# A change to a kernel

A Trainium2 kernel in raw Bass. Each change is traced through the code before it is run; then its result is given, and at the end why.

## The inputs

From the reference program:

~~~python
kernel_name = 'mk_sandwich_d1_jaxref_r8_5f1181'
~~~

The reference program's inputs, by name, type and shape:

~~~text
L0_attn_x: float32 [4, 512, 256]
L0_attn_Wq: float32 [256, 256]
L0_attn_Wk: float32 [256, 256]
L0_attn_Wv: float32 [256, 256]
L0_attn_Wo: float32 [256, 256]
L0_ffn_positions: int32 [2, 128]
L0_ffn_ln1_w: float32 [256]
L0_ffn_ln2_w: float32 [256]
L0_ffn_q_w: float32 [3072, 256]
L0_ffn_kv_w: float32 [4160, 256]
L0_ffn_o_w: float32 [256, 2048]
L0_ffn_gate_w: float32 [16, 256]
L0_ffn_w1: float32 [16, 352, 256]
L0_ffn_w2: float32 [16, 256, 176]
L0_ffn_sh_gu_w: float32 [704, 256]
L0_ffn_sh_down_w: float32 [256, 352]
~~~

## The kernel

This version passes the check below. Parts that the changes do not touch are left out, as marked.

~~~python
from contextlib import ExitStack
import concourse.bass as bass
from concourse import mybir
F32 = mybir.dt.float32
F32R = mybir.dt.float32r
BF16 = mybir.dt.bfloat16
ALU = mybir.AluOpType
ACT = mybir.ActivationFunctionType
AX = mybir.AxisListType
ds = bass.ds
P = 128
HI, LO = 0, 1
PARTS = ((HI, HI), (LO, HI), (HI, LO))
MASKED = -1e30
LN_EPS = 1e-5
RMS_EPS = 1e-6
def run_steps(eng, step, total, period, first, ahead):
    loops = (total - first - ahead) // period
    for k in range(first):
        step(0, k)
    with eng.Fori(0, loops) as it:
        for k in range(first, first + period):
# ... lines 23 to 34 stand in the diff
    T = B * TB // P
    TPB = TB // P
    H1, H2 = 16, 2 * qkvo2_d.shape[0]
    DH1 = D // H1
    GH = P // DH1
    G1 = B * H1 // GH
    E = gate_d.shape[2]
    EI = 176
    MG, _, MGC, _ = moe_d.shape
    TOPK = 4
# ... lines 45 to 52 left out
    ctx = ExitStack()
    with ctx:
        def sb(stack, name, shape, dt=F32):
            return stack.enter_context(nc.sbuf_tensor(name, shape, dt))
        def sem(name):
            return ctx.enter_context(nc.semaphore(name))
        bank = [ctx.enter_context(nc.psum_tensor(f"bank{i}", [P, 512], F32)) for i in range(8)]
        x_sb = sb(ctx, "x_sb", [P, T, D])
        hs = sb(ctx, "hs", [P, T, D])
        acc = sb(ctx, "acc", [P, C, B * TB])
        xT = sb(ctx, "xT", [P, 2, C, B * TB], F32R)
        ident = sb(ctx, "ident", [P, P])
        ident_b = sb(ctx, "ident_b", [P, P], BF16)
        mask_f = sb(ctx, "mask_f", [P, P])
# ... lines 67 to 73 stand in the diff
        raw_moe = sb(ctx, "raw_moe", [P, MGC, 3 * C * P])
        st6 = sb(ctx, "st6", [P, T, 6])
        sm = sb(ctx, "sm", [P, 12, T])
        v1 = hs[:, :, :].rearrange("p t d -> p (t d)").rearrange("p (g k n) -> p g k n", g=G1, k=TPB)
        oT1 = acc[:, :, :].rearrange("p c t -> p (c t)").rearrange("p (g t) -> p g t", g=G1)
        q1_hl = xT[:, :, :, :].rearrange("p a c t -> p (a c t)").rearrange("p (g a t) -> p g a t", g=G1, a=2)
# ... lines 80 to 83 left out
            xn2 = sb(last, "xn2", [P, T, D])
# ... lines 85 to 106 left out
        with ExitStack() as l3:
            moe_hl = sb(l3, "moe_hl", [P, MGC, 2, 3 * C * P], F32R)
            sel_c = sb(l3, "sel_c", [64, MGC, P], F32R)
            sel_f = sb(l3, "sel_f", [64, MG, MGC, P])
            wT = sb(l3, "wT", [64, B * TB], F32R)
            h_s = sb(l3, "h_s", [P, 2, TB])
            h_t = sb(l3, "h_t", [P, 2, TB])
# ... lines 114 to 121 stand in the diff
        chain = sem("chain")
        root_in = sem("root_in"); root = sem("root")
        sel_ok = sem("sel_ok")
        pool_met = sem("pool_met")
        ph1_xn = sem("ph1_xn"); ph1_tp = sem("ph1_tp"); ph1_xT = sem("ph1_xT"); ph1_mm = sem("ph1_mm")
        ph1_tlo = sem("ph1_tlo"); ph1_wh = sem("ph1_wh"); ph1_wl = sem("ph1_wl"); ph1_hi = sem("ph1_hi"); ph1_lo = sem("ph1_lo"); ph1_v = sem("ph1_v")
        a1_sel = sem("a1_sel"); a1_stk = sem("a1_stk"); a1_s = sem("a1_s"); a1_max = sem("a1_max")
        a1_exp = sem("a1_exp"); a1_rcp = sem("a1_rcp"); a1_norm = sem("a1_norm"); a1_t = sem("a1_t")
        a1_pta = sem("a1_pta"); a1_ptd = sem("a1_ptd"); a1_pv = sem("a1_pv"); a1_vpad = sem("a1_vpad")
        a1_zero = sem("a1_zero"); a1_o = sem("a1_o")
        m_y = sem("m_y"); m_nrm = sem("m_nrm"); m_u = sem("m_u"); m_x1 = sem("m_x1"); m_rms = sem("m_rms")
        m_xna = sem("m_xna"); m_xnd = sem("m_xnd"); m_hs = sem("m_hs"); m_tp = sem("m_tp"); m_hi = sem("m_hi"); m_lo = sem("m_lo")
        b_rawqkv = sem("b_rawqkv"); b_rawo = sem("b_rawo"); b_wqkv = sem("b_wqkv"); b_wo = sem("b_wo")
        b_qkv = sem("b_qkv"); b_hi = sem("b_hi"); b_lo = sem("b_lo"); b_s = sem("b_s"); b_max = sem("b_max")
        b_exp = sem("b_exp"); b_rcp = sem("b_rcp"); b_norm = sem("b_norm"); b_t = sem("b_t")
# ... lines 137 to 149 stand in the diff
        def meet(eng, i):
            eng.drain().then_inc(fence[i], 1)
            eng.wait_ge(fence[i], 5)
        S1_BANK, S1_COL = (0, 1, 2, 2), (0, 0, 0, 2 * P)
# ... lines 154 to 161 left out
        def pool_wait(pool, sem_, value):
            pool.wait_ge(sem_, value)
            if not isinstance(value, int):
                pool.sem_inc(pool_met, 1)
        def f32(ap):
            return ap.bitcast(F32)
        block = ctx.enter_context(nc.Block())
        PAIRS1 = GH // 2
        N1 = G1 * GH
        PER2 = 2 * B
# ... lines 172 to 178 stand in the diff
                sp.dma_start(x_sb[:, TPB * b:TPB * (b + 1), :],
                             x_d[b].rearrange("(j p) d -> p j d", p=P)).then_inc(x_in[b], 16)
                if b == 0:
                    sp.dma_start(qkv1[:, :, :], qkv1_d).then_inc(w1_in, 16)
            sp.dma_start(sel_raw[:, :], stack_d).then_inc(sel_in, 16)
            sp.dma_start(wo1[:, :, :], wo1_d).then_inc(wo1_in, 16)
            sp.dma_start(ln_w[:, :, :], ln_w_d).then_inc(small_in, 16)
            sp.dma_start(gate_raw[:, :, :], gate_d).then_inc(gate_in, 16)
            sp.dma_start(raw_qkv[:, :], qkvo2_d[0, :, 0:2 * WQKV2]).then_inc(b_rawqkv, 16)
# ... lines 188 to 191 left out
            with sp.Fori(1, H2 // 2) as h:
# ... lines 193 to 195 left out
                sp.wait_ge(b_wo, h * 1)
                sp.dma_start(raw_o[:, :], qkvo2_d[ds(h, 1), :, 2 * WQKV2:].rearrange("a p n -> p (a n)"))\
                    .then_inc(b_rawo, 16)
            meet(sp, 2)
            with sp.Fori(1, MG) as g:
                sp.wait_ge(e_split, g * MGC)
# ... lines 202 to 208 stand in the diff
        @block.gpsimd
        def _(pool):
            pool.memset(ident[:, :], 0.0).then_inc(const, 1)
            pool.memset(mask_f[:, :], 0.0).then_inc(const, 1)
            pool.wait_ge(const, 2)
            pool.affine_select(out=ident[:, :], in_=ident[:, :], compare_op=ALU.not_equal, fill=1.0, base=0,
                               pattern=[[-1, P]], channel_multiplier=1).then_inc(const, 1)
            pool.affine_select(out=mask_f[:, :], in_=mask_f[:, :], compare_op=ALU.is_ge, fill=MASKED, base=0,
                               pattern=[[-1, P]], channel_multiplier=1).then_inc(const, 1)
# ... lines 218 to 260 left out
            def step2(it, k):
# ... lines 262 to 265 left out
                if k % PER2 == PER2 - 1 and (not static or n + 1 < N2):
                    pair = it + (k + 1) // PER2
                    pool_wait(pool, b_rawqkv, pair * 16 + 16)
                    pool_wait(pool, b_qkv, n * 3 + 3)
                    split2(raw_qkv, w2_hl, pair * 2 + 1, b_wqkv)
                if k % PER2 == 1 and (not static or PER2 < n < N2):
                    pair = it + k // PER2
                    pool_wait(pool, b_rawo, pair * 16 + 16)
                    pool_wait(pool, b_e, (n - 1) * C)
# ... lines 275 to 302 stand in the diff
                if not static or n < NE:
# ... lines 304 to 316 stand in the diff
            def take_root(cols=slice(0, T)):
                roots[0] += 1
                act.wait_ge(root_in, roots[0])
                act.activation(sm[:, 5, cols], sm[:, 3, cols], ACT.Sqrt).then_inc(root, 1)
# ... lines 321 to 332 left out
            for b in range(B):
                for m in range(4):
                    dst, scale = (q1_hl, SCALE1) if m < 2 else (k1_hl, 1.0)
                    act.wait_ge(ph1_mm, b * 6 + (m + 1))
                    act.activation(dst[:, b * 2 + m % 2, HI, :], bank[2 + m][:, :], ACT.Copy, scale=scale)\
                       .then_inc(ph1_hi, 1)
                if b == 0:
                    act.wait_ge(sel_in, 16)
                    act.activation(sel[:, :], sel_raw[:, :], ACT.Copy).then_inc(sel_ok, 1)
                if b + 1 < B:
# ... lines 343 to 349 stand in the diff
                        ins = act.activation(
                            v1[:, b * 2 + c, 2 * i:2 * i + 2, :],
                            bank[6 + i][:, :].rearrange("p (j c n) -> p c j n", j=2, c=C)[:, c], ACT.Copy)
                    ins.then_inc(ph1_v, 1)
            meet(act, 0)
            def take_stack(m_par, count):
                for w in range(2):
                    act.wait_ge(a1_sel, count + w + 1)
# ... lines 358 to 404 left out
            def norm_half(b):
                for i in (TPB * b + 2, TPB * b + 3):
                    act.activation(mid_sb[:, i, :], x_sb[:, i, :], ACT.Identity, bias=sm[:, 7, i:i + 1],
                                   scale=sm[:, 9, i:i + 1]).then_inc(m_xna, 1)
            def take_xT(b):
                for c in range(C):
                    act.wait_ge(m_tp, b * C + c + 1)
                    act.activation(xT[:, HI, c, TB * b:TB * (b + 1)], bank[(b * C + c) % 4][:, :], ACT.Copy,
                                   scale=ln_w[:, 0, c:c + 1]).then_inc(m_hi, 1)
# ... lines 414 to 418 left out
            def step2(it, k):
# ... lines 420 to 440 left out
                if here:
                    for t in range(TPB):
# ... lines 443 to 446 left out
                        act.activation(p2[:, k % 2, POFF[qi]:POFF[qi + 1]], s2(t),
                                       ACT.Exp, bias=stat2[:, 0, k % 2, t:t + 1],
                                       accum_out=stat2[:, 1, k % 2, t:t + 1]).then_inc(b_exp, 1)
                    act.wait_ge(b_rcp, n + 1)
                    for t in range(TPB):
                        qi = TPB - 1 - t
                        pt = p2[:, k % 2, POFF[qi]:POFF[qi + 1]]
                        act.activation(pt, pt, ACT.Copy, scale=stat2[:, 2, k % 2, t:t + 1]).then_inc(b_norm, 1)
                if prev:
                    act.wait_ge(b_pv, n * TPB)
                    if not static or n >= 2:
                        act.wait_ge(b_e, (n - 1) * C)
# ... lines 459 to 490 stand in the diff
                act.activation(h_s[:, k % 2, :], bank[k % 2][:, :], ACT.Silu).then_inc(e_silu, 1)
                act.wait_ge(e_h, n + 1)
# ... lines 493 to 500 stand in the diff
            def link(*instructions):
                for ins in instructions:
                    ins.then_inc(chain, 1)
                links[0] += len(instructions)
                dve.wait_ge(chain, links[0])
            roots = [0]
            mean, rstd, dif, var, tmp, rt, sq = (sm[:, i, :] for i in (0, 1, 2, 3, 4, 5, 6))
            def rsqrt(dst, cols):
                roots[0] += 1
                dve.wait_ge(root, roots[0])
                link(dve.reciprocal(dst[:, cols], rt[:, cols]))
                link(dve.tensor_tensor(tmp[:, cols], dst[:, cols], dst[:, cols], ALU.mult))
                link(dve.tensor_tensor(tmp[:, cols], tmp[:, cols], var[:, cols], ALU.mult))
                link(dve.tensor_scalar(tmp[:, cols], tmp[:, cols], -0.5, 1.5, ALU.mult, ALU.add))
                link(dve.tensor_tensor(dst[:, cols], dst[:, cols], tmp[:, cols], ALU.mult))
            def row_stats(eps, square_mean=False, cols=slice(0, T)):
                mean_, dif_, var_, sq_, st = (a[:, cols] for a in (mean, dif, var, sq, st6))
                link(dve.tensor_tensor(mean_, st[:, :, 1], st[:, :, 4], ALU.add),
                     dve.tensor_tensor(dif_, st[:, :, 1], st[:, :, 4], ALU.subtract),
                     dve.tensor_tensor(var_, st[:, :, 2], st[:, :, 5], ALU.add))
                link(dve.tensor_tensor(dif_, dif_, dif_, ALU.mult),
                     dve.tensor_scalar(mean_, mean_, 0.5, None, ALU.mult))
                link(dve.scalar_tensor_tensor(var_, dif_, D / 4.0, var_, ALU.mult, ALU.add),
                     dve.tensor_tensor(sq_, mean_, mean_, ALU.mult))
                if square_mean:
                    link(dve.tensor_scalar(var_, var_, 1.0 / D, eps, ALU.mult, ALU.add))
                    dve.tensor_tensor(var_, var_, sq_, ALU.add).then_inc(root_in, 1)
                else:
                    dve.tensor_scalar(var_, var_, 1.0 / D, eps, ALU.mult, ALU.add).then_inc(root_in, 1)
                rsqrt(rstd, cols)
            def tile_stats(src):
                link(*[dve.bn_stats(st6[:, i, :], src[:, i, :]) for i in range(T)])
# ... lines 533 to 545 left out
            for b in range(B):
# ... lines 547 to 556 left out
                for m in range(4):
                    dst, scale = (q1_hl, SCALE1) if m < 2 else (k1_hl, 1.0)
                    dve.wait_ge(ph1_hi, b * 4 + (m + 1))
                    dve.scalar_tensor_tensor(dst[:, b * 2 + m % 2, LO, :], bank[2 + m][:, :], scale,
# ... lines 561 to 567 stand in the diff
                n = it * GH + k
                static = isinstance(n, int)
                softmax, values = not static or n < N1, not static or n >= 1
                def row_max(t):
# ... lines 572 to 635 left out
            def norm_half(b):
                for i in (TPB * b, TPB * b + 1):
                    dve.tensor_scalar(mid_sb[:, i, :], x_sb[:, i, :], mean[:, i:i + 1], rms_scale[:, i:i + 1],
                                      ALU.subtract, ALU.mult).then_inc(m_xnd, 1)
            def take_xT(b):
                for c in range(C):
                    dve.wait_ge(m_hi, b * C + c + 1)
                    cols = slice(TB * b, TB * (b + 1))
                    dve.scalar_tensor_tensor(xT[:, LO, c, cols], bank[(b * C + c) % 4][:, :], ln_w[:, 0, c:c + 1],
                                             f32(xT[:, HI, c, cols]), ALU.mult, ALU.subtract).then_inc(m_lo, 1)
# ... lines 646 to 650 left out
            def step2(it, k):
# ... lines 652 to 680 left out
                if here:
                    dve.wait_ge(b_exp, n * TPB + TPB)
                    dve.reciprocal(stat2[:, 2, k % 2, :], stat2[:, 1, k % 2, :]).then_inc(b_rcp, 1)
                if prev:
                    dve.wait_ge(b_oh, n * 1)
                    dve.tensor_tensor(o2[:, LO, :], bank[7][:, :], f32(o2[:, HI, :]), ALU.subtract)\
                       .then_inc(b_ol, 1)
            run_steps(dve, step2, N2 + 2, PER2, 4, 4)
            meet(dve, 2)
            for g in range(T // 2):
# ... lines 691 to 774 stand in the diff
                for i, (a, b) in enumerate(pairs):
                    ins = pe.matmul(out, a, b, start=start and i == 0, stop=stop and i == len(pairs) - 1, **kw)
                return ins
# ... lines 778 to 878 left out
            for g in range(T // 2):
                for r in range(2):
                    b, j = divmod(2 * g + r, TPB)
# ... lines 882 to 903 stand in the diff
                if b >= 2:
                    pe.wait_ge(m_lo, C * (b - 1))
                for c in range(C):
                    for j in range(TPB):
                        ins = pe.transpose(bank[(b * C + c) % 4][:, P * j:P * (j + 1)],
                                           mid_sb[:, TPB * b + j, P * c:P * (c + 1)], ident[:, :])
                    ins.then_inc(m_tp, 1)
            def step2(it, k):
# ... lines 912 to 985 left out
                        scores(t)
                if prev:
                    for t in range(TPB):
# ... lines 989 to 1014 stand in the diff
                                         for d in range(C) for s, m in PARTS])
# ... lines 1016 to 1042 stand in the diff
    from concourse.bass_utils import run_bass_kernel_spmd
    x = np.asarray(inputs["L0_attn_x"])
    D = x.shape[2]
    C = D // P
    def rows(w):
        w = np.asarray(w)
        return w.T.reshape(w.shape[1] // P, P, w.shape[0]).transpose(1, 0, 2)
# ... lines 1050 to 1060 left out
    qkvo2 = np.concatenate([a.reshape(H2 // 2, P, -1) for a in parts], axis=2)
    ln_w = np.stack([np.asarray(inputs[f"L0_ffn_ln{i}_w"]).reshape(C, P).T for i in (1, 2)], axis=1)
    gate = rows(inputs["L0_ffn_gate_w"])
    w1, w2 = np.asarray(inputs["L0_ffn_w1"]), np.asarray(inputs["L0_ffn_w2"])
    sh1, sh2 = np.asarray(inputs["L0_ffn_sh_gu_w"]), np.asarray(inputs["L0_ffn_sh_down_w"])
# ... lines 1066 to 1074 stand in the diff
    for pair in range(4):
        for half in range(2):
            for w, parts in enumerate((((0, 1), (2, 3)), ((0, 2), (1, 3)))):
                for a in range(2):
                    for part in parts[a]:
# ... lines 1080 to 1090 left out
~~~

## The check

Each version is built for the chip and then run in the instruction-level simulator with its race detector on. The run must end, and the outputs must be finite and agree with the reference within bounds. A version can fail by a data race, a semaphore race, a deadlock, NaN or inf, wrong values, a read of memory that it has not written, or a refusal by the build. The simulator fills memory that was never written with NaN and refuses most reads of bytes that still belong to an earlier tile.

## Change 1, to the kernel above

~~~diff
--- before.py
+++ after.py
@@ -23,12 +23,6 @@
             step(it, k)
     for k in range(first, total - loops * period):
         step(loops, k)
-def first_then_loop(eng, step, total):
-    step(0)
-    with eng.Fori(1, total) as i:
-        step(i)
-def later(i):
-    return not isinstance(i, int) or i > 0
 def sandwich_kernel(nc, x_d, qkv1_d, wo1_d, qkvo2_d, ln_w_d, gate_d, moe_d, stack_d, out_d):
     B, TB, D = x_d.shape
     C = D // P
@@ -67,7 +61,7 @@
         mask_b = sb(ctx, "mask_b", [P, P], BF16)
         ln_w = sb(ctx, "ln_w", [P, 2, C])
         gate_raw = sb(ctx, "gate_raw", [P, C, E])
-        gate_hl = sb(ctx, "gate_hl", [P, 2, C, E], F32R)
+        gate_hl = sb(ctx, "gate_hl", [P, C, 2, E], F32R)
         wo1 = sb(ctx, "wo1", [P, C, D])
         raw_qkv = sb(ctx, "raw_qkv", [P, 2 * WQKV2])
         raw_o = sb(ctx, "raw_o", [P, 2 * D])
@@ -114,8 +108,10 @@
             h_hl = sb(l3, "h_hl", [P, 2, 2, TB], F32R)
             lg = sb(l3, "lg", [P, T, E])
             pr = sb(l3, "pr", [P, T, E])
+            wtok = sb(l3, "wtok", [P, T, E + 2])
+            with ExitStack() as logit:
+                lgT = sb(logit, "lgT", [2 * E, B * TB])
             rk = sb(l3, "rk", [P, T, E, E], BF16)
-            wtok = sb(l3, "wtok", [P, T, E + 2])
         x_in = [sem(f"x_in{b}") for b in range(B)]
         w1_in = sem("w1_in"); wo1_in = sem("wo1_in"); sel_in = sem("sel_in"); small_in = sem("small_in")
         const = sem("const")
@@ -137,13 +133,14 @@
         b_pth = sem("b_pth"); b_ptl = sem("b_ptl"); b_pv = sem("b_pv"); b_oh = sem("b_oh"); b_ol = sem("b_ol")
         b_e = sem("b_e"); b_acc = sem("b_acc")
         r_tp = sem("r_tp"); r_hid = sem("r_hid"); r_xn = sem("r_xn"); r_tp2 = sem("r_tp2"); r_hi = sem("r_hi")
-        r_lo = sem("r_lo"); r_lg = sem("r_lg"); r_sub = sem("r_sub"); r_exp = sem("r_exp"); r_w = sem("r_w")
+        r_sq = sem("r_sq"); r_rms = sem("r_rms"); r_xna = sem("r_xna"); r_lgT = sem("r_lgT"); r_lgl = sem("r_lgl")
+        r_row = sem("r_row"); r_lo = sem("r_lo"); r_lg = sem("r_lg"); r_sub = sem("r_sub"); r_exp = sem("r_exp"); r_w = sem("r_w")
         r_tp3 = sem("r_tp3"); r_wh = sem("r_wh"); r_wl = sem("r_wl"); r_gate = sem("r_gate")
         r_sel = sem("r_sel"); r_zero = sem("r_zero")
         e_raw = sem("e_raw"); e_split = sem("e_split"); e_g = sem("e_g"); e_w = sem("e_w"); e_u = sem("e_u")
         e_silu = sem("e_silu"); e_sw = sem("e_sw"); e_h = sem("e_h"); e_hh = sem("e_hh"); e_hlo = sem("e_hlo")
         e_dn = sem("e_dn"); e_acc = sem("e_acc")
-        f_tp = sem("f_tp"); f_y = sem("f_y"); f_u = sem("f_u"); f_nrm = sem("f_nrm"); f_out = sem("f_out")
+        f_last = sem("f_last"); f_tp = sem("f_tp"); f_y = sem("f_y"); f_u = sem("f_u"); f_nrm = sem("f_nrm"); f_out = sem("f_out")
         stored = sem("stored")
         b_half = sem("b_half"); b_acc0 = sem("b_acc0"); e_half = sem("e_half"); e_sel = sem("e_sel"); gate_ok = sem("gate_ok"); gate_lo = sem("gate_lo"); gate_in = sem("gate_in")
         fence = [sem(f"fence{i}") for i in range(3)]
@@ -172,7 +169,19 @@
         N2 = H2 * B
         PER3 = B * MGC
         NE = MG * PER3
+        SHC = 2 * EI // P
+        SHU = SHC * B
         u_out = xn2
+        def place(k):
+            if k < SHU:
+                b, r, w = k // SHC, k % SHC, SHC
+                return b, r, r == 0, r == w - 1, b
+            if k < PER3:
+                w = MGC - SHC
+                b, r = (k - SHU) // w, (k - SHU) % w
+                return b, SHC + r, r == 0, r == w - 1, B + b
+            b, r = k % PER3 // MGC, k % MGC
+            return b, r, r == 0, r == MGC - 1, B * (1 + k // PER3) + b
         @block.sync
         def _(sp):
             for b in range(B):
@@ -202,7 +211,10 @@
                 sp.dma_start(raw_moe[:, :, :], moe_d[ds(g, 1)].rearrange("a p c n -> p (a c) n"))\
                     .then_inc(e_raw, 16)
             for b in range(B):
-                sp.wait_ge(f_out, b + 1)
+                if b < B - 1:
+                    sp.wait_ge(f_out, b + 1)
+                else:
+                    sp.wait_ge(f_last, 1)
                 sp.dma_start(out_d[b].rearrange("(j p) d -> p j d", p=P),
                              u_out[:, TPB * b:TPB * (b + 1), :]).then_inc(stored, 16)
             sp.wait_ge(stored, 16 * B)
@@ -275,28 +287,35 @@
                     split2(raw_o, wo2_hl, pair * 2 + 2, b_wo)
             run_steps(pool, step2, N2, PER2, 2, 2)
             meet(pool, 2)
-            pool.memset(sel_f[:, :, :, :], 1.0).then_inc(r_sel, 1)
             pool.memset(f32(wT[:, :]), 0.0).then_inc(r_zero, 1)
-            pool.wait_ge(r_sel, 1)
-            cnt = 1
-            for half in range(2):
-                part = sel_f[32 * half:32 * half + 32, :, :, :].rearrange("p g c n -> p (g c n)")
-                width = MG * MGC * P
-                for base, sign in ((0, 1), (EI - 1, -1)):
-                    pool.affine_select(out=part, in_=part, compare_op=ALU.is_ge, fill=0.0, base=base,
-                                       pattern=[[sign, width]], channel_multiplier=-sign * EI).then_inc(r_sel, 1)
-                    cnt += 1
-                    pool.wait_ge(r_sel, cnt)
-            def split_moe(g, c, count):
-                pool.tensor_copy(sel_c[:, c, :], sel_f[:, g, c, :]).then_inc(e_sel, 1)
+            def split_moe(c, count):
                 pool_wait(pool, e_half, count)
                 pool.tensor_tensor(moe_hl[:, c, LO, :], raw_moe[:, c, :], f32(moe_hl[:, c, HI, :]),
                                    ALU.subtract).then_inc(e_split, 1)
+            def take_rows(g, c):
+                pool.tensor_copy(sel_c[:, c, :], sel_f[:, g, c, :]).then_inc(e_sel, 1)
+            def all_rows(g0, g1):
+                pool.memset(sel_f[:, g0:g1, :, :], 1.0).then_inc(r_sel, 1)
+            def bound_rows(g0, g1, half, first_edge, count):
+                pool.wait_ge(r_sel, count)
+                part = sel_f[32 * half:32 * half + 32, g0:g1, :, :].rearrange("p g c n -> p (g c n)")
+                skipped = g0 * MGC * P
+                base, sign = (skipped, 1) if first_edge else (EI - 1 - skipped, -1)
+                pool.affine_select(out=part, in_=part, compare_op=ALU.is_ge, fill=0.0, base=base,
+                                   pattern=[[sign, (g1 - g0) * MGC * P]], channel_multiplier=-sign * EI)\
+                    .then_inc(r_sel, 1)
             pool_wait(pool, e_raw, 16)
-            for c in range(MGC):
-                split_moe(0, c, c + 1)
+            for c in range(SHC):
+                split_moe(c, c + 1)
             pool.wait_ge(r_tp, T // 2)
             pool.memset(acc[:, :, :], 0.0).then_inc(r_zero, 1)
+            all_rows(0, 1)
+            for i in range(4):
+                bound_rows(0, 1, i // 2, i % 2 == 0, i + 1)
+            pool.wait_ge(r_sel, 5)
+            for c in range(SHC, MGC):
+                take_rows(0, c)
+                split_moe(c, c + 1)
             def step3(it, k):
                 n = it * PER3 + k
                 static = isinstance(n, int)
@@ -304,13 +323,25 @@
                     pool_wait(pool, e_hh, n + 1)
                     pool.tensor_tensor(h_hl[:, k % 2, LO, :], h_t[:, k % 2, :], f32(h_hl[:, k % 2, HI, :]),
                                        ALU.subtract).then_inc(e_hlo, 1)
+                if static and n == 0:
+                    all_rows(1, MG)
+                if static and 1 <= n <= 4:
+                    pool.wait_ge(e_hlo, n + 1)
+                    bound_rows(1, MG, (n - 1) // 2, n % 2 == 1, n + 5)
+                    pool.wait_ge(r_sel, n + 6)
                 m = k - 2
-                if 0 <= m < PER3 and m // MGC == B - 1 and (not static or it + 1 < MG):
-                    c = m % MGC
-                    pool_wait(pool, e_raw, it * 16 + 32)
+                if m >= 0 and place(m)[0] == B - 1 and (not static or it + m // PER3 + 1 < MG):
+                    c = place(m)[1]
+                    pool_wait(pool, e_raw, it * 16 + 16 * (m // PER3 + 2))
                     pool_wait(pool, e_dn, (n - 1) * C)
-                    split_moe(it + 1, c, it * MGC + (MGC + c + 1))
-            run_steps(pool, step3, NE + 2, PER3, 2, 4)
+                    take_rows(it + (m // PER3 + 1), c)
+                    split_moe(c, it * MGC + (MGC * (m // PER3 + 1) + c + 1))
+            run_steps(pool, step3, NE + 2, PER3, PER3 + 2, 4)
+            for b in range(B - 1):
+                pool.wait_ge(f_u, TPB * (b + 1))
+                tiles = slice(TPB * b, TPB * (b + 1))
+                pool.tensor_tensor(u_out[:, tiles, :], u_out[:, tiles, :], x_sb[:, tiles, :], ALU.add)\
+                    .then_inc(f_out, 1)
         @block.scalar
         def _(act):
             roots = [0]
@@ -343,7 +374,7 @@
                     take_xT1(b + 1)
                 else:
                     act.wait_ge(gate_in, 16)
-                    act.activation(gate_hl[:, HI, :, :], gate_raw[:, :, :], ACT.Copy).then_inc(gate_ok, 1)
+                    act.activation(gate_hl[:, :, HI, :], gate_raw[:, :, :], ACT.Copy).then_inc(gate_ok, 1)
                 for i in range(2):
                     act.wait_ge(ph1_mm, b * 6 + (5 + i))
                     for c in range(C):
@@ -459,32 +490,44 @@
                     act.activation(o2[:, HI, :], bank[7][:, :], ACT.Copy).then_inc(b_oh, 1)
             run_steps(act, step2, N2 + 2, PER2, 4, 4)
             meet(act, 2)
+            def moe_hi(c):
+                act.activation(moe_hl[:, c, HI, :], raw_moe[:, c, :], ACT.Copy).then_inc(e_half, 1)
             act.wait_ge(e_raw, 16)
-            for c in range(MGC):
-                act.activation(moe_hl[:, c, HI, :], raw_moe[:, c, :], ACT.Copy).then_inc(e_half, 1)
+            for c in range(SHC):
+                moe_hi(c)
+            for i in range(T):
+                act.wait_ge(r_hid, i // 2 + 1)
+                act.activation(xn2[:, i, :], hs[:, i, :], ACT.Square, accum_out=sm[:, 10, i:i + 1]).then_inc(r_sq, 1)
             take_root()
-            for b in range(B):
+            act.wait_ge(r_rms, 1)
+            act.wait_ge(r_sq, T)
+            def norm_half(b):
+                for i in (TPB * b + 2, TPB * b + 3):
+                    act.activation(xn2[:, i, :], hs[:, i, :], ACT.Copy, scale=sm[:, 1, i:i + 1]).then_inc(r_xna, 1)
+            def take_xT(b):
                 for c in range(C):
                     act.wait_ge(r_tp2, b * C + c + 1)
                     act.activation(xT[:, HI, c, TB * b:TB * (b + 1)], bank[b * C + c][:, :], ACT.Copy,
                                    scale=ln_w[:, 1, c:c + 1]).then_inc(r_hi, 1)
-            act.wait_ge(r_sub, 1)
-            act.activation(pr[:, :, :], lg[:, :, :], ACT.Exp).then_inc(r_exp, 1)
-            act.wait_ge(r_zero, 1)
             for b in range(B):
+                norm_half(b)
+                if b:
+                    take_xT(b - 1)
+            take_xT(B - 1)
+            for c in range(SHC, MGC):
+                moe_hi(c)
+            def take_weights(b):
                 act.wait_ge(r_tp3, b + 1)
-                act.activation(wT[0:E + 2, TB * b:TB * (b + 1)], bank[1 + b][0:E + 2, :], ACT.Copy)\
+                act.activation(wT[0:E + 2, TB * b:TB * (b + 1)], bank[4 if b == 0 else 5][0:E + 2, :], ACT.Copy)\
                    .then_inc(r_wh, 1)
-            def moe_hi(c):
-                act.activation(moe_hl[:, c, HI, :], raw_moe[:, c, :], ACT.Copy).then_inc(e_half, 1)
             def step3(it, k):
                 n = it * PER3 + k
                 static = isinstance(n, int)
                 m = k - 2
-                if 0 <= m < PER3 and m // MGC == B - 1 and (not static or it + 1 < MG):
-                    act.wait_ge(e_raw, it * 16 + 32)
+                if m >= 0 and place(m)[0] == B - 1 and (not static or it + m // PER3 + 1 < MG):
+                    act.wait_ge(e_raw, it * 16 + 16 * (m // PER3 + 2))
                     act.wait_ge(e_dn, (n - 1) * C)
-                    moe_hi(m % MGC)
+                    moe_hi(place(m)[1])
                 if static and n >= NE:
                     return
                 act.wait_ge(e_g, n + 1)
@@ -493,8 +536,30 @@
                 if not static or n >= 2:
                     act.wait_ge(e_dn, (n - 1) * C)
                 act.activation(h_hl[:, k % 2, HI, :], h_t[:, k % 2, :], ACT.Copy).then_inc(e_hh, 1)
-            run_steps(act, step3, NE, PER3, 2, 3)
-            take_root()
+                if static and n == 0:
+                    for b in range(B):
+                        act.wait_ge(r_row, b + 1)
+                        act.activation(lgT[:, TB * b:TB * (b + 1)], bank[4 + b % 2][0:2 * E, :], ACT.Copy)\
+                           .then_inc(r_lgT, 1)
+                if static and n == 1:
+                    act.wait_ge(r_lg, 1)
+                    act.activation(pr[:, :, :], bank[5][:, :].rearrange("p (t a e) -> p t a e", t=T, a=2)[:, :, 1, :],
+                                   ACT.Copy).then_inc(r_lgl, 1)
+                    act.wait_ge(r_sub, 1)
+                    act.activation(pr[:, :, :], lg[:, :, :], ACT.Exp).then_inc(r_exp, 1)
+                if static and n == SHU - 1:
+                    act.wait_ge(r_zero, 1)
+                    take_weights(0)
+                    take_weights(1)
+                if static and SHU <= n < SHU + B - 2:
+                    take_weights(n - SHU + 2)
+            run_steps(act, step3, NE, PER3, PER3 + 2, 3)
+            take_root(slice(0, TPB * (B - 1)))
+            take_root(slice(TPB * (B - 1), T))
+            act.wait_ge(f_nrm, 1)
+            for i in range(TPB * (B - 1)):
+                act.activation(u_out[:, i, :], hs[:, i, :], ACT.Identity, bias=sm[:, 7, i:i + 1],
+                               scale=sm[:, 1, i:i + 1]).then_inc(f_u, 1)
         @block.vector
         def _(dve):
             links = [0]
@@ -561,7 +626,7 @@
                                              f32(dst[:, b * 2 + m % 2, HI, :]), ALU.mult, ALU.subtract)\
                        .then_inc(ph1_lo, 1)
             dve.wait_ge(gate_ok, 1)
-            dve.tensor_tensor(gate_hl[:, LO, :, :], gate_raw[:, :, :], f32(gate_hl[:, HI, :, :]), ALU.subtract)\
+            dve.tensor_tensor(gate_hl[:, :, LO, :], gate_raw[:, :, :], f32(gate_hl[:, :, HI, :]), ALU.subtract)\
                .then_inc(gate_lo, 1)
             meet(dve, 0)
             def step1(it, k):
@@ -691,84 +756,134 @@
                 dve.wait_ge(r_tp, g + 1)
                 two = hs[:, 2 * g:2 * g + 2, :].rearrange("p j d -> p (j d)")
                 dve.tensor_tensor(two, two, bank[g][:, :], ALU.add).then_inc(r_hid, 1)
-            dve.wait_ge(r_hid, T // 2)
-            tile_stats(hs)
-            row_stats(RMS_EPS, square_mean=True)
-            for i in range(T):
-                dve.tensor_scalar(xn2[:, i, :], hs[:, i, :], rstd[:, i:i + 1], None, ALU.mult).then_inc(r_xn, 1)
-            for b in range(B):
+            dve.wait_ge(r_sq, T)
+            dve.tensor_scalar(var, sm[:, 10, :], 1.0 / D, RMS_EPS, ALU.mult, ALU.add).then_inc(root_in, 1)
+            dve.wait_ge(root_in, roots[0] + 1)
+            rsqrt(rstd, slice(0, T))
+            dve.memset(wtok[:, :, 0:2], 1.0).then_inc(r_rms, 1)
+            def norm_half2(b):
+                for i in (TPB * b, TPB * b + 1):
+                    dve.tensor_scalar(xn2[:, i, :], hs[:, i, :], rstd[:, i:i + 1], None, ALU.mult).then_inc(r_xn, 1)
+            def take_xT2(b):
                 for c in range(C):
                     dve.wait_ge(r_hi, b * C + c + 1)
                     cols = slice(TB * b, TB * (b + 1))
                     dve.scalar_tensor_tensor(xT[:, LO, c, cols], bank[b * C + c][:, :], ln_w[:, 1, c:c + 1],
                                              f32(xT[:, HI, c, cols]), ALU.mult, ALU.subtract).then_inc(r_lo, 1)
-            logits = bank[0][:, 0:T * E].rearrange("p (t e) -> p t e", t=T)
-            col = sm[:, 7, :]
+            for b in range(B):
+                norm_half2(b)
+                if b:
+                    take_xT2(b - 1)
+            take_xT2(B - 1)
+            col = sm[:, 11, :]
             def wide(ap):
                 return ap.unsqueeze(2).to_broadcast([P, T, E])
-            dve.wait_ge(r_lg, 1)
-            link(dve.tensor_reduce(col, logits, AX.X, ALU.max))
-            dve.tensor_tensor(lg[:, :, :], logits, wide(col), ALU.subtract).then_inc(r_sub, 1)
-            dve.wait_ge(r_exp, 1)
-            link(dve.tensor_reduce(col, pr[:, :, :], AX.X, ALU.add))
-            link(dve.reciprocal(col, col))
-            link(dve.tensor_tensor(pr[:, :, :], pr[:, :, :], wide(col), ALU.mult))
-            ranks = []
-            for e in range(E):
-                own = pr[:, :, e:e + 1]
-                if e:
-                    ranks.append(dve.tensor_tensor(rk[:, :, e, 0:e], pr[:, :, 0:e],
-                                                   own.to_broadcast([P, T, e]), ALU.is_ge))
-                ranks.append(dve.tensor_tensor(rk[:, :, e, e:E], pr[:, :, e:E],
-                                               own.to_broadcast([P, T, E - e]), ALU.is_gt))
-            link(*ranks)
-            link(dve.tensor_reduce(lg[:, :, :], rk[:, :, :, :], AX.X, ALU.add))
-            link(dve.tensor_scalar(lg[:, :, :], lg[:, :, :], float(TOPK), None, ALU.is_lt))
-            link(dve.tensor_tensor(pr[:, :, :], pr[:, :, :], lg[:, :, :], ALU.mult))
-            link(dve.tensor_reduce(col, pr[:, :, :], AX.X, ALU.add))
-            link(dve.reciprocal(col, col))
-            dve.memset(wtok[:, :, E:E + 2], 1.0).then_inc(r_w, 1)
-            dve.tensor_tensor(wtok[:, :, 0:E], pr[:, :, :], wide(col), ALU.mult).then_inc(r_w, 1)
-            for b in range(B):
+            def logits_less_max():
+                dve.wait_ge(r_lgl, 1)
+                link(dve.tensor_tensor(lg[:, :, :], pr[:, :, :],
+                                       bank[5][:, :].rearrange("p (t a e) -> p t a e", t=T, a=2)[:, :, 0, :], ALU.add))
+                link(dve.tensor_reduce(col, lg[:, :, :], AX.X, ALU.max))
+                dve.tensor_tensor(lg[:, :, :], lg[:, :, :], wide(col), ALU.subtract).then_inc(r_sub, 1)
+            def probabilities():
+                dve.wait_ge(r_exp, 1)
+                link(dve.tensor_reduce(col, pr[:, :, :], AX.X, ALU.add))
+                link(dve.reciprocal(col, col))
+                link(dve.tensor_tensor(pr[:, :, :], pr[:, :, :], wide(col), ALU.mult))
+            def compare(experts):
+                above = []
+                for e in experts:
+                    own = pr[:, :, e:e + 1]
+                    if e:
+                        above.append(dve.tensor_tensor(rk[:, :, e, 0:e], pr[:, :, 0:e],
+                                                       own.to_broadcast([P, T, e]), ALU.is_ge))
+                    above.append(dve.tensor_tensor(rk[:, :, e, e:E], pr[:, :, e:E],
+                                                   own.to_broadcast([P, T, E - e]), ALU.is_gt))
+                link(*above)
+            def count_ranks():
+                w = E // 2
+                while w > 1:
+                    link(dve.tensor_tensor(rk[:, :, :, 0:w], rk[:, :, :, 0:w], rk[:, :, :, w:2 * w], ALU.add))
+                    w //= 2
+                link(dve.tensor_tensor(lg[:, :, :], rk[:, :, :, 0], rk[:, :, :, 1], ALU.add))
+            def weights():
+                link(dve.tensor_scalar(lg[:, :, :], lg[:, :, :], float(TOPK), None, ALU.is_lt))
+                link(dve.tensor_tensor(pr[:, :, :], pr[:, :, :], lg[:, :, :], ALU.mult))
+                link(dve.tensor_reduce(col, pr[:, :, :], AX.X, ALU.add))
+                link(dve.reciprocal(col, col))
+                dve.tensor_tensor(wtok[:, :, 2:], pr[:, :, :], wide(col), ALU.mult).then_inc(r_w, 1)
+            def take_weights(b):
                 dve.wait_ge(r_wh, b + 1)
                 cols = slice(TB * b, TB * (b + 1))
-                dve.tensor_tensor(wT[32:32 + E + 2, cols], bank[1 + b][0:E + 2, :], f32(wT[0:E + 2, cols]),
+                dve.tensor_tensor(wT[32:32 + E + 2, cols], bank[4 if b == 0 else 5][0:E + 2, :], f32(wT[0:E + 2, cols]),
                                   ALU.subtract).then_inc(r_wl, 1)
-            dve.wait_ge(r_zero, 2)
+            def final_tiles(g, bank_):
+                dve.wait_ge(f_tp, g + 1)
+                two = hs[:, 2 * g:2 * g + 2, :].rearrange("p j d -> p (j d)")
+                dve.tensor_tensor(two, two, bank_[:, :], ALU.add).then_inc(f_y, 1)
+                dve.wait_ge(f_y, g + 1)
+                link(*[dve.bn_stats(st6[:, i, :], hs[:, i, :]) for i in (2 * g, 2 * g + 1)])
             def step3(it, k):
                 n = it * PER3 + k
                 static = isinstance(n, int)
                 par = k % 2
                 if not static or n < NE:
                     dve.wait_ge(e_silu, n + 1)
-                    dve.wait_ge(e_w, n + 1)
+                    if k >= SHU:
+                        dve.wait_ge(e_w, n - (SHU - 1))
                     if not static or n >= 2:
                         dve.wait_ge(e_hlo, n - 1)
-                    dve.tensor_tensor(h_t[:, par, :], h_s[:, par, :], bank[4][:, :], ALU.mult).then_inc(e_sw, 1)
+                    gated = h_s[:, par, :]
+                    if k >= SHU:
+                        gated = h_t[:, par, :]
+                        dve.tensor_tensor(gated, h_s[:, par, :], bank[4][:, :], ALU.mult).then_inc(e_sw, 1)
                     dve.wait_ge(e_u, n + 1)
-                    dve.wait_ge(e_sw, n + 1)
-                    dve.tensor_tensor(h_t[:, par, :], h_t[:, par, :], bank[2 + par][:, :], ALU.mult)\
-                       .then_inc(e_h, 1)
-                if k % MGC == 0 and (not static or n > 0):
-                    b = (k // MGC - 1) % B
+                    if k >= SHU:
+                        dve.wait_ge(e_sw, n - (SHU - 1))
+                    dve.tensor_tensor(h_t[:, par, :], gated, bank[2 + par][:, :], ALU.mult).then_inc(e_h, 1)
+                if k and place(k - 1)[3]:
+                    b = place(k - 1)[0]
+                    if static and n == SHC:
+                        dve.wait_ge(r_zero, 2)
                     for c in range(C):
                         dve.wait_ge(e_dn, n * C - (C - 1 - c))
                         cols = slice(TB * b, TB * (b + 1))
                         dve.tensor_tensor(acc[:, c, cols], acc[:, c, cols], bank[6 + c][:, :], ALU.add)\
                            .then_inc(e_acc, 1)
-            run_steps(dve, step3, NE + 1, PER3, 2, 3)
-            for g in range(T // 2):
-                dve.wait_ge(f_tp, g + 1)
-                two = hs[:, 2 * g:2 * g + 2, :].rearrange("p j d -> p (j d)")
-                dve.tensor_tensor(two, two, bank[g][:, :], ALU.add).then_inc(f_y, 1)
-            dve.wait_ge(f_y, T // 2)
-            tile_stats(hs)
-            row_stats(LN_EPS)
+                if static and n == 1:
+                    logits_less_max()
+                if static and n == 2:
+                    probabilities()
+                    compare(range(0, 4))
+                if static and n == 3:
+                    compare(range(4, 9))
+                if static and n == 4:
+                    compare(range(9, 14))
+                if static and n == 5:
+                    compare(range(14, E))
+                    count_ranks()
+                if static and n == 6:
+                    weights()
+                if static and n == SHU - 1:
+                    take_weights(0)
+                    take_weights(1)
+                if static and SHU <= n < SHU + B - 2:
+                    take_weights(n - SHU + 2)
+                r = n - (NE - PER3) if static else 0
+                if r > MGC and r < PER3 and r % MGC in (1, 2):
+                    final_tiles(2 * (r // MGC - 1) + r % MGC - 1, bank[5])
+                if static and n == NE - 1:
+                    row_stats(LN_EPS, cols=slice(0, TPB * (B - 1)))
+                    done = slice(0, TPB * (B - 1))
+                    dve.scalar_tensor_tensor(offset[:, done], mean[:, done], -1.0, rstd[:, done], ALU.mult, ALU.mult)\
+                       .then_inc(f_nrm, 1)
+            run_steps(dve, step3, NE + 1, PER3, PER3 + 2, 3)
+            for g in (T // 2 - 2, T // 2 - 1):
+                final_tiles(g, bank[g % 2])
+            row_stats(LN_EPS, cols=slice(T - TPB, T))
             link(*[dve.tensor_scalar(u_out[:, i, :], hs[:, i, :], mean[:, i:i + 1], rstd[:, i:i + 1],
-                                     ALU.subtract, ALU.mult) for i in range(T)])
-            for i in range(0, T, TPB):
-                dve.tensor_tensor(u_out[:, i:i + TPB, :], u_out[:, i:i + TPB, :], x_sb[:, i:i + TPB, :], ALU.add)\
-                   .then_inc(f_out, 1)
+                                     ALU.subtract, ALU.mult) for i in range(T - TPB, T)])
+            dve.tensor_tensor(u_out[:, T - TPB:, :], u_out[:, T - TPB:, :], x_sb[:, T - TPB:, :], ALU.add)\
+               .then_inc(f_last, 1)
         @block.tensor
         def _(pe):
             def product(out, pairs, start=True, stop=True, **kw):
@@ -882,22 +997,13 @@
                     ins = product(bank[g][:, D * r:D * (r + 1)],
                                   [(oT1[:, 2 * b + c, P * j:P * (j + 1)], wo1[:, c, :]) for c in range(C)])
                 ins.then_inc(m_y, 1)
-            def turn_all(src, ready, done):
-                for b in range(B):
-                    pe.wait_ge(ready, TPB * (b + 1))
+            def turn_acc(g, bank_, done):
+                for r in range(2):
                     for c in range(C):
-                        for j in range(TPB):
-                            ins = pe.transpose(bank[b * C + c][:, P * j:P * (j + 1)],
-                                               src[:, TPB * b + j, P * c:P * (c + 1)], ident[:, :])
-                        ins.then_inc(done, 1)
-            def turn_acc(done):
-                for g in range(T // 2):
-                    for r in range(2):
-                        for c in range(C):
-                            i = 2 * g + r
-                            ins = pe.transpose(bank[g][:, D * r + P * c:D * r + P * (c + 1)],
-                                               acc[:, c, P * i:P * (i + 1)], ident[:, :])
-                    ins.then_inc(done, 1)
+                        i = 2 * g + r
+                        ins = pe.transpose(bank_[:, D * r + P * c:D * r + P * (c + 1)],
+                                           acc[:, c, P * i:P * (i + 1)], ident[:, :])
+                ins.then_inc(done, 1)
             for b in range(B):
                 pe.wait_ge(m_xna, 2 * (b + 1))
                 pe.wait_ge(m_xnd, 2 * (b + 1))
@@ -989,26 +1095,30 @@
                         values_of(t)
             run_steps(pe, step2, N2 + 2, PER2, 4, 4)
             meet(pe, 2)
-            turn_acc(r_tp)
+            for g in range(T // 2):
+                turn_acc(g, bank[g], r_tp)
             pe.wait_ge(r_hid, T // 2)
-            turn_all(xn2, r_xn, r_tp2)
-            pe.wait_ge(r_lo, B * C)
-            pe.wait_ge(gate_lo, 1)
-            for i in range(T):
-                ins = product(bank[0][:, E * i:E * (i + 1)],
-                              [(xT[:, s, c, P * i:P * (i + 1)], gate_hl[:, m, c, :])
-                               for c in range(C) for s, m in PARTS])
-            ins.then_inc(r_lg, 1)
-            pe.wait_ge(r_w, 2)
             for b in range(B):
+                pe.wait_ge(r_xn, 2 * (b + 1))
+                pe.wait_ge(r_xna, 2 * (b + 1))
+                for c in range(C):
+                    for j in range(TPB):
+                        ins = pe.transpose(bank[b * C + c][:, P * j:P * (j + 1)],
+                                           xn2[:, TPB * b + j, P * c:P * (c + 1)], ident[:, :])
+                    ins.then_inc(r_tp2, 1)
+            def turn_weights(b):
+                if b == 0:
+                    pe.wait_ge(r_w, 1)
+                if b >= 2:
+                    pe.wait_ge(r_wl, b)
                 for j in range(TPB):
-                    ins = pe.transpose(bank[1 + b][0:E + 2, P * j:P * (j + 1)], wtok[:, TPB * b + j, :], ident[:, :])
+                    ins = pe.transpose(bank[4 if b == 0 else 5][0:E + 2, P * j:P * (j + 1)], wtok[:, TPB * b + j, :],
+                                       ident[:, :])
                 ins.then_inc(r_tp3, 1)
-            pe.wait_ge(r_wl, B)
             def step3(it, k):
                 n = it * PER3 + k
                 static = isinstance(n, int)
-                b, c = k % PER3 // MGC, k % MGC
+                b, c, opens, _, _ = place(k)
                 cols = slice(TB * b, TB * (b + 1))
                 def up(out, first):
                     return product(out, [(moe_hl[:, c, s, first + P * d:first + P * (d + 1)], xT[:, m, d, cols])
@@ -1016,27 +1126,63 @@
                 if not static or n < NE:
                     if b == 0:
                         pe.wait_ge(e_split, it * MGC + (MGC * (k // PER3) + c + 1))
+                    if static and n == 0:
+                        pe.wait_ge(r_lo, C)
                     if not static or n >= 2:
                         pe.wait_ge(e_silu, n - 1)
                     up(bank[k % 2][:, :], 0).then_inc(e_g, 1)
-                    pe.wait_ge(e_sw, n * 1)
-                    pe.matmul(bank[4][:, :], sel_c[:, c, :], wT[:, cols], start=True, stop=True).then_inc(e_w, 1)
+                    if k >= SHU:
+                        if not static or n > SHU:
+                            pe.wait_ge(e_sw, n - SHU)
+                        if static and n < PER3 and opens:
+                            pe.wait_ge(r_wl, b + 1)
+                        pe.matmul(bank[4][:, :], sel_c[:, c, :], wT[:, cols], start=True, stop=True).then_inc(e_w, 1)
+                    if static and n == 0:
+                        pe.wait_ge(r_lo, 2 * C)
                     if not static or n >= 2:
                         pe.wait_ge(e_h, n - 1)
                     up(bank[2 + k % 2][:, :], C * P).then_inc(e_u, 1)
                 if not static or n >= 1:
-                    cc = (k - 1) % MGC
+                    _, cc, opens, closes, runs = place(k - 1)
                     pe.wait_ge(e_hlo, n * 1)
                     for d in range(C):
-                        if cc == 0 and (not static or n > MGC):
-                            pe.wait_ge(e_acc, it * (C * B) + (k - 1) // MGC * C)
+                        if opens and (not static or n > 1):
+                            pe.wait_ge(e_acc, it * (C * B) + C * runs)
                         product(bank[6 + d][:, :],
                                 [(moe_hl[:, cc, s, 2 * C * P + P * d:2 * C * P + P * (d + 1)],
                                   h_hl[:, (k - 1) % 2, m, :]) for s, m in PARTS],
-                                start=(cc == 0), stop=(cc == MGC - 1)).then_inc(e_dn, 1)
-            run_steps(pe, step3, NE + 1, PER3, 2, 3)
-            pe.wait_ge(e_acc, MG * B * C)
-            turn_acc(f_tp)
+                                start=opens, stop=closes).then_inc(e_dn, 1)
+                if static and n == 0:
+                    pe.wait_ge(gate_lo, 1)
+                    pe.wait_ge(r_lo, C * B)
+                    for b in range(B):
+                        if b >= 2:
+                            pe.wait_ge(r_lgT, b - 1)
+                        product(bank[4 + b % 2][0:2 * E, :],
+                                [(gate_hl[:, d, :, :].rearrange("p a e -> p (a e)"), xT[:, m, d, TB * b:TB * (b + 1)])
+                                 for d in range(C) for m in (HI, LO)]).then_inc(r_row, 1)
+                if static and n == 1:
+                    pe.wait_ge(r_lgT, B)
+                    for i in range(T):
+                        ins = pe.transpose(bank[5][:, 2 * E * i:2 * E * (i + 1)], lgT[:, P * i:P * (i + 1)],
+                                           ident[0:2 * E, 0:2 * E])
+                    ins.then_inc(r_lg, 1)
+                if static and n == SHU - 1:
+                    turn_weights(0)
+                    turn_weights(1)
+                if static and SHU <= n < SHU + B - 2:
+                    turn_weights(n - SHU + 2)
+                r = n - (NE - PER3) if static else 0
+                if r > MGC and r < PER3 and r % MGC in (1, 2):
+                    g = 2 * (r // MGC - 1) + r % MGC - 1
+                    pe.wait_ge(e_acc, C * (B * MG + r // MGC))
+                    if g:
+                        pe.wait_ge(f_y, g)
+                    turn_acc(g, bank[5], f_tp)
+            run_steps(pe, step3, NE + 1, PER3, PER3 + 2, 3)
+            pe.wait_ge(e_acc, (MG + 1) * B * C)
+            for g in (T // 2 - 2, T // 2 - 1):
+                turn_acc(g, bank[g % 2], f_tp)
 def kernel(**inputs):
     import numpy as np
     import concourse.bacc as bacc
@@ -1066,9 +1212,9 @@
     EI, SI = w1.shape[1] // 2, sh2.shape[1]
     MG, MGC = 5, 5
     pad = np.zeros((MG * MGC * P - w1.shape[0] * EI - SI, D), w1.dtype)
-    g_w = rows(np.concatenate([w1[:, :EI].reshape(-1, D), sh1[:SI], pad]))
-    u_w = rows(np.concatenate([w1[:, EI:].reshape(-1, D), sh1[SI:], pad]))
-    d_w = np.concatenate([w2.transpose(0, 2, 1).reshape(-1, D), sh2.T, pad])
+    g_w = rows(np.concatenate([sh1[:SI], w1[:, :EI].reshape(-1, D), pad]))
+    u_w = rows(np.concatenate([sh1[SI:], w1[:, EI:].reshape(-1, D), pad]))
+    d_w = np.concatenate([sh2.T, w2.transpose(0, 2, 1).reshape(-1, D), pad])
     chunks = [a.reshape(P, C, MG, MGC, P).transpose(2, 0, 3, 1, 4).reshape(MG, P, MGC, C * P) for a in (g_w, u_w)]
     moe = np.concatenate(chunks + [d_w.reshape(MG, MGC, P, D).transpose(0, 2, 1, 3)], axis=3)
     stack = np.zeros((P, 4, 2, 2, P), np.float32)
~~~

### Trace

1. Hunks in order.
   - Two helpers go.
   - `gate_hl` becomes `[P, C, 2, E]`.
   - `wtok` moves; `lgT` opens and closes in its own stack before `rk`.
   - New semaphores `r_sq, r_rms, r_xna, r_lgT, r_lgl, r_row, f_last`.
   - `place(k)` reorders the units.
   - sp takes its last store from `f_last`.
   - Pool builds `sel_f` in two parts, splits chunks in a new order and adds the last residual.
   - Scalar gains Square sums, half of the norm, `lgT`, weights inside `step3` and the last norm.
   - Vector spreads routing over steps 1 to 9 and adds `final_tiles`.
   - Tensor moves logits and weight transposes into `step3`.
   - The host puts shared weights first.

2. Sizes. Banks `b * C + c` and `T // 2` give B=4, C=2, T=16, TB=512, TPB=4, D=256. `2 * E * i` filling one bank gives E=16. MG=MGC=5, PER3=20, NE=100, SHC=352//128=2, SHU=8. `lgT` is 2048*4 = 8192 bytes per partition and `rk` is 16*16*16*2 = 8192, so the peak does not grow.

3. Does `rk` overwrite `lgT` early? The transposes that read `lgT` raise `r_lg`; scalar then raises `r_lgl`, vector `r_sub`, scalar `r_exp`, and only after `dve.wait_ge(r_exp, 1)` comes `compare`. Ordered.

4. `gate_hl`: both writers and the reader use the new index order. `p a e -> p (a e)` gives 32 columns, HI then LO. The product over d and m gives rows 0–15 for HI and 16–31 for LO; transposed, `a=0` plus `a=1` is the full logit. Consistent.

5. RMS chain. Scalar waits `r_hid, i // 2 + 1` and squares into `xn2` as scratch. Can vector's `norm_half2` collide with that scratch? Vector first waits `r_sq, T`. Its `root_in` increment matches one `take_root()`, and `rsqrt` waits for the same count. The `wtok` memset raises `r_rms` after a linked `rstd`, so scalar reads `sm[:, 1]` complete. Scalar also waits `r_sq, T` before overwriting `xn2`. Tensor waits both `r_xn` and `r_xna` at 2(b+1). Closed.

6. Banks entering `step3`. Unit 0 writes bank 0 after `r_lo` ≥ 2 (banks 0, 1 read out) and bank 2 after `r_lo` ≥ 4 (banks 2, 3). Unit 1 uses banks 1 and 3, already free. Row products use banks 4 and 5 after `r_lo` ≥ 8, which also frees 6 and 7 before the first down product at n=1. No conflict there.

7. Banks 4 and 5 afterwards. Row b=2 waits `r_lgT` 1, b=3 waits 2; the transposes into bank 5 wait for 4. Scalar reads bank 5 first, vector only after `r_lgl`. At n=7 `turn_weights(0)` waits `r_w` 1, raised at vector step 6 after the last logit read. Bank 5 is reused for b=2 at `r_wl` 2, for b=3 at 3. The gate product at k=8 takes bank 4 after `r_wl` 1. PSUM's bank × quadrant rule in the Trainium skill is thus kept.

8. Could these in-step waits cycle? At n=7 tensor ends with transposes, scalar then copies to `wT`, vector subtracts, tensor step 8 waits `r_wl` 1: a chain forward. At n=1 vector waits `r_lgl`; scalar reaches it after `e_h` 2, which vector raised earlier in step 1. At n=0 scalar waits `r_row`, which needs only `r_lo`, `gate_lo` and earlier `r_lgT`. No cycle.

9. `place`: units 0–7 are b=k//2, chunks 0, 1; 8–19 are b=(k-8)//3, chunks 2–4; then b-major groups of five. Runs: 0–3, 4–7, then 8+b at k=20. Vector adds after units 1, 3, 5, 7, 10, 13, 16, 19, 24 and so on. Tensor waits `e_acc >= it*8 + 2*runs` on opening, which is every earlier run. Unit 2 (n=3) waits 2, raised at vector step 2. The total is 24 runs, 48 = (MG+1)*B*C.

10. `run_steps` with first=22: tensor has (101-22-3)//20 = 3 loops, k 22–41, n 22–81, then static k 22–40, n 82–100. Scalar has 75//20 = 3 loops, pool 76//20 = 3. In the loops `e_w` and `e_sw` at n-7 match units from 8 on; tensor waits `e_sw` n-8, unit n-1. The up and silu parity holds since 20 is even.

11. Weight refill. Pool k=8, m=6: last user of chunk 0 in group 0 is unit 6; `e_dn` 14 means units 0–6 are done. `e_raw` 32 is the second load, issued at `e_split` 5. Chunks 2–4 follow at k=19–21. Counts are 6..10, and tensor unit 20 waits 6, unit 24 waits 10. In the loop m=35..39 gives 16*3+16it and 5*2+5it+c+1. At it=3 the guard 5<5 stops it. Matches on scalar and pool.

12. `sel_f`: group 0 reaches `r_sel` 5 before `take_rows`. At n=0 it becomes 6, n=1..4 lead to 10, and the first row of group 1 is copied at n=8. `skipped` 640 shifts the base with the right sign. `sel_c` has no wait of its own, but `e_split` comes from a later Pool instruction on the same partitions or more; the Trainium skill gives GPSIMD per-core FIFO, and completion needs all cores, so the copy has landed.

13. Values. Host row u belongs to row u//176: 0 and 1 are shared, where `wtok[:, :, 0:2]` is 1.0; experts start at 2, as in `wtok[:, :, 2:]`. Units 0–7 cover rows 0–255, all weight 1, so skipping the gate is right: `h_s * bank`. Padding falls to row 18, which `wT` keeps zero. `count_ranks` halves 8, 4, 2, then adds the last pair; counts up to 15 are exact in bf16.

14. The tail. r=6, 7, 11, 12, 16, 17 give g=0..5. Tensor waits `e_acc` 42 at r=6: 20 runs before the last group plus one. That is raised at vector step 85. Bank 5 is recycled on `f_y`. For g=6, 7 banks 0 and 1: `e_acc` 48 follows `e_dn` 200, `e_hlo` 100, `e_h` 100 and `e_silu` 100, so silu has read them.

15. Last norm. Does vector block in step 99 on `root` while scalar needs it? `e_h` 100 is raised earlier in that step, so scalar finishes unit 99 and reaches `take_root`. Second root needs only vector's `f_tp` tail. `f_nrm` covers `mean`, `rstd` and `offset` for 12 tiles; scalar reads columns 0–11 while vector writes 12–15. `offset` is defined in left-out lines; scalar's bias row 7 fits the earlier `norm_half`. Pool waits `f_u` 4, 8, 12, and sp waits `f_out` 1–3, then `f_last`. Disjoint tiles.

16. Every suspicion closed. The riskiest new access is the reuse of bank 4 by the gate product at unit 8, closed by `pe.wait_ge(r_wl, b + 1)`; next is `lgT` under `rk`, closed by the `r_exp` chain. The remaining doubt is the unseen `offset` row and builder rules. The forecast is a pass.

Verdict before the run: it passes the check (chance of passing: 83 in 100).

### Result

The version passed the check.

## Why change 1 passed

A near version failed with a data race:

~~~text
RaceCondition: Serialization hazard (Pool instruction with Q7 core 2 reading SBUF partitions 32-47 then Pool instruction with Q7 core 0 reading SBUF partitions 32-47): the earlier instruction is Pool instruction #151 and engine Pool is only synchronized with Pool instructions through #150 when the current instruction issues; two Q7 cores both reading, or both writing, the same 16 SBUF partitions at the same time can corrupt data and hang the Pool engine (seen on trn2 hardware). Make the Pool engine wait for the earlier instruction's completion before it issues the current one.
Earlier instruction:
[cut]
~~~

From that version to this one:

~~~diff
--- before.py
+++ after.py
@@ -327,7 +327,7 @@
                     all_rows(1, MG)
                 if static and 1 <= n <= 4:
+                    pool.wait_ge(e_hlo, n + 1)
                     bound_rows(1, MG, (n - 1) // 2, n % 2 == 1, n + 5)
-                if static and n == 5:
-                    pool.wait_ge(r_sel, 10)
+                    pool.wait_ge(r_sel, n + 6)
                 m = k - 2
                 if m >= 0 and place(m)[0] == B - 1 and (not static or it + m // PER3 + 1 < MG):
~~~

The tightest place is Pool's second build of `sel_f`, with its memset at unit 0 and its selects at units 1 to 4 of `step3`. There `bound_rows(1, MG, ...)` alternates with the 128-partition subtraction into `h_hl`. For `half` 1 (n = 3 and 4) the operand starts at partition 32. Cores are counted from the operand's start, so core 0 takes partitions 32–47, which core 2 takes in the subtraction.

`pool.wait_ge(e_hlo, n + 1)` keeps it right before the select: `e_hlo` reaches n + 1 when unit n's subtraction completes. `pool.wait_ge(r_sel, n + 6)` does so after it: `r_sel` is 6 after the memset and n + 6 after select n, so the next subtraction cannot overlap.

The near version lacked the first wait and, in place of the second, had only `r_sel` 10 at n = 5. Its message names core 2 then core 0 on 32–47, with Pool synchronized through #150 but not #151. That fits n = 3, likely: the `r_sel` 8 wait covers the n = 2 select, and the subtraction after it is #151.

The rule about two cores on the same 16 partitions comes from the message. The Trainium skill adds that consecutive Pool instructions are not a barrier between Q7 cores. The group-0 build has `r_sel` waits around each select. A chip run of this version is not run.

The trace in hindsight. The forecast was right. Step 12 is the step that mattered, and it is incomplete: it counted `r_sel` correctly to 5, 6 and 10, but did not ask which Q7 core serves partitions 32–47 when the operand starts at 32, and passed over the `e_hlo` wait. Step 16 therefore ranked the reuse of bank 4 and `lgT` under `rk` as the riskiest accesses and left this hazard out. Steps 3, 6, 7, 9 and 14 recount correctly and close real PSUM and SBUF reuse. Step 15 rested on a left-out line for `offset`; the pass settles it for the simulator.

To carry over. When Pool work on a partition range that does not start at 0 is interleaved with full-width Pool work, map the Q7 cores from each operand's start and check for a completion wait on both sides of it.
